# A change to a kernel

A Trainium2 kernel in Tile for eight cores. Each change is traced through the code before it is run; then its result is given, and at the end why.

## The inputs

From the reference program:

~~~python
kernel_name = 'mk_seq_postln_d1_jaxref_r8_f0b7d1'
~~~

The reference program's inputs, by name, type and shape, before any split over the cores:

~~~text
L0_attn_w: bfloat16 [16, 256, 128]
L0_attn_Wq: bfloat16 [128, 128]
L0_attn_Wk: bfloat16 [128, 128]
L0_attn_Wv: bfloat16 [128, 128]
L0_attn_Wr: bfloat16 [128, 128]
L0_attn_u_bias: bfloat16 [16, 8]
L0_attn_v_bias: bfloat16 [16, 8]
L0_ffn_Wg: bfloat16 [128, 8]
L0_ffn_bg: bfloat16 [8]
L0_ffn_W1: bfloat16 [8, 128, 512]
L0_ffn_b1: bfloat16 [8, 512]
L0_ffn_W2: bfloat16 [8, 512, 128]
L0_ffn_b2: bfloat16 [8, 128]
~~~

## The kernel

This version passes the check below.

~~~python
import numpy as np
import ml_dtypes
import concourse.tile as tile
import concourse.bass as bass
from concourse import mybir
from concourse.replica_groups import get_cc_xor_peer_info
BF = mybir.dt.bfloat16
F32 = mybir.dt.float32
ACT = mybir.ActivationFunctionType
ALU = mybir.AluOpType
AX = mybir.AxisListType
C = 16
A = 16
ML = 48
NB = C + 1
MW = ML + NB
TOFF = 240
TW = 496
def _r(pos):
    inv = 1.0 / 10000.0 ** (np.arange(0, 128, 2) / 128.0)
    pos = np.asarray(pos, dtype=np.float64)
    e = np.zeros((128, pos.size))
    e[0::2] = np.sin(inv[:, None] * pos)
    e[1::2] = np.cos(inv[:, None] * pos)
    return e
def _tables():
    tl = np.arange(-(256 - C), 0)
    tu = np.arange(C + 1, 256)
    SL = np.concatenate([_r(255 - c + tl) for c in range(C)], 0)
    SU = np.concatenate([_r(tu - c - 257) for c in range(C)], 0)
    VL = np.linalg.svd(SL, full_matrices=False)[2][:ML]
    VU = np.linalg.svd(SU, full_matrices=False)[2][:ML]
    BL = (SL @ VL.T).reshape(C, 128, ML)
    BU = (SU @ VU.T).reshape(C, 128, ML)
    coef = np.zeros((128, C, 2, MW))
    e = np.arange(NB)
    for c in range(C):
        coef[:, c, 0, :ML] = BL[c]
        coef[:, c, 0, ML:] = _r(255 - c + e) * (e <= c)
        coef[:, c, 1, :NB] = _r(e - c - 257) * (e >= c + 2)
        coef[:, c, 1, NB:] = BU[c]
    T = np.zeros((128, TW))
    T[:ML, tl + TOFF] = VL
    T[ML + e, e + TOFF] = 1.0
    T[MW + np.arange(ML)[:, None], tu[None, :] + TOFF] = VU
    T[MW + ML, :] = 1.0
    return coef.reshape(128, C * 2 * MW).astype(ml_dtypes.bfloat16), T.astype(ml_dtypes.bfloat16)
def input_shard_spec():
    return {"L0_attn_w": (("core_a", "core_b", "hbm"), None, None)}
def kernel(tc, ins, outs):
    nc = tc.nc
    x, out = ins["L0_attn_w"], outs[0]
    coef_np, T_np = _tables()
    ident_np = np.eye(128)
    hm_np = ((np.arange(128)[:, None] // 8) % 4 == np.arange(4)[None, :]).astype(np.float32)
    cst_np = np.concatenate([ident_np.astype(ml_dtypes.bfloat16), hm_np.view(ml_dtypes.bfloat16), T_np], 1)
    one_d = nc.inline_tensor(np.ones((1, 256), ml_dtypes.bfloat16), name="one_c")
    sel_d = nc.inline_tensor(np.repeat(np.eye(8), 128, axis=1).astype(ml_dtypes.bfloat16), name="sel_c")
    coef_d = nc.inline_tensor(coef_np, name="coef_c")
    cst_d = nc.inline_tensor(cst_np, name="cst_c")
    SC = float(1.0 / np.sqrt(8.0).astype(np.float32))
    with tc.sbuf_pool(name="cst", bufs=1) as cp, tc.sbuf_pool(name="wk", bufs=2) as wk, \
            tc.psum_pool(name="ps", bufs=3) as ps, tc.psum_pool(name="pm", bufs=2) as pm:
        xq = cp.tile([128, 2, 2, 128], BF, name="xq")
        xn = cp.tile([128, 4, 128], BF, name="xn")
        wn = cp.tile([128, 4, 128], BF, name="wn")
        cst = cp.tile([128, 136], BF, name="cst")
        TTt = cp.tile([128, TW], BF, name="TTt")
        coef = cp.tile([128, C * 2 * MW], BF, name="coef")
        uv = cp.tile([128, 2], BF, name="uv")
        nc.sync.dma_start(out=xq[:], in_=x.rearrange("b (p t) d -> p b t d", t=2))
        nc.scalar.dma_start(out=cst[:], in_=cst_d[:, 0:136])
        nc.gpsimd.dma_start(out=wn[:, 0, :], in_=ins["L0_attn_Wq"][:, :])
        nc.sync.dma_start(out=wn[:, 1, :], in_=ins["L0_attn_Wr"][:, :])
        nc.sync.dma_start(out=uv[:, 1:2], in_=ins["L0_attn_v_bias"].rearrange("h (d o) -> (h d) o", o=1))
        nc.gpsimd.dma_start(out=uv[:, 0:1], in_=ins["L0_attn_u_bias"].rearrange("h (d o) -> (h d) o", o=1))
        nc.scalar.preload_act_table_set("natural_log_exp_and_others")
        nc.sync.dma_start(out=coef[:, 0:16 * MW], in_=coef_d[:, 0:16 * MW])
        nc.sync.dma_start(out=wn[:, 2, :], in_=ins["L0_attn_Wk"][:, :])
        nc.sync.dma_start(out=wn[:, 3, :], in_=ins["L0_attn_Wv"][:, :])
        nc.sync.dma_start(out=coef[:, 16 * MW:32 * MW], in_=coef_d[:, 16 * MW:32 * MW])
        nc.sync.dma_start(out=TTt[:], in_=cst_d[:, 136:136 + TW])
        w1 = cp.tile([128, 8, 512], BF, name="w1")
        w1b = cp.tile([128, 8, 512], BF, name="w1b")
        w1p = cp.tile([128, 8, 512], BF, name="w1p")
        for e in range(0, 8, 2):
            nc.sync.dma_start(out=w1[:, e:e + 2, :], in_=ins["L0_ffn_W1"][e:e + 2].rearrange("e d f -> d e f"))
            nc.sync.dma_start(out=w1b[:, e:e + 2, :], in_=ins["L0_ffn_W1"][e:e + 2, 127:128, :].rearrange("e o f -> o e f").broadcast_to([128, 2, 512]))
        nc.sync.dma_start(out=w1p[127:128, :, :], in_=ins["L0_ffn_b1"].rearrange("(o e) f -> o e f", o=1))
        x1ms = [cp.tile([128, 256], BF, name=f"x1m{I}") for I in range(2)]
        for t in x1ms:
            nc.sync.dma_start(out=t[127:128, :], in_=one_d[:, :])
        nc.sync.dma_start(out=xn[:], in_=x.rearrange("b (n p) d -> p (b n) d", p=128))
        wg = cp.tile([128, 8], BF, name="wg")
        nc.sync.dma_start(out=wg[:], in_=ins["L0_ffn_Wg"][:, :])
        bg = cp.tile([128, 8], BF, name="bg")
        nc.sync.dma_start(out=bg[:], in_=ins["L0_ffn_bg"].rearrange("(o e) -> o e", o=1).broadcast_to([128, 8]))
        sel = cp.tile([8, 8, 128], BF, name="sel")
        nc.sync.dma_start(out=sel[:], in_=sel_d[:, :].rearrange("k (e m) -> k e m", e=8))
        w2 = cp.tile([128, 8, 4, 128], BF, name="w2")
        for e in range(8):
            nc.sync.dma_start(out=w2[:, e, :, :], in_=ins["L0_ffn_W2"][e].rearrange("(g f) d -> f g d", f=128))
        ident = cst[:, 0:128]
        hm = cst[:, 128:136].bitcast(F32)
        TT = TTt
        wz = cp.tile([128, 512], BF, name="wz")
        nc.vector.memset(wz[:], 0.0)
        def warm(bank, k):
            for _ in range(k):
                nc.tensor.matmul(bank, wz[:, 0:128], wz[:], start=True, stop=True)
        WT = cp.tile([128, 2 * C + 1, 128], BF, name="WT")
        nc.vector.memset(WT[:, :, MW:128], 0.0)
        WTf = WT[:].rearrange("p c m -> p (c m)")
        qxv = cp.tile([128, 4, 2, 258], BF, name="qxv")
        nc.vector.memset(qxv[:, :, :, 256:258], 0.0)
        vx = cp.tile([128, 4, 16, 9], BF, name="vx")
        nc.gpsimd.memset(vx[:, :, :, 8:9], 1.0)
        onec = cp.tile([128, 1], BF, name="onec")
        nc.gpsimd.memset(onec[:], 1.0)
        eps = cp.tile([128, 1], F32, name="eps")
        nc.gpsimd.memset(eps[:], 1e-5)
        mh = cp.tile([128, 2], F32, name="mh")
        nc.gpsimd.memset(mh[:], -0.5)
        b2 = cp.tile([128, 128], BF, name="b2")
        nc.gpsimd.memset(b2[:], 0.0)
        nc.sync.dma_start(out=b2[0:8, :], in_=ins["L0_ffn_b2"][:, :])
        xg = cp.tile([128, 8, 128], BF, name="xg")
        rzs = cp.tile([128, 2, 2, 16, 1], F32, name="rzs")
        gbs = [cp.tile([128, 2, 128], BF, name=f"gb{I}") for I in range(2)]
        for g in gbs:
            nc.gpsimd.memset(g[:], 0.0)
        ev = [cp.tile([128 if k == 0 else 64, 8, 256], BF, name=f"ev{k}") for k in range(3)]
        for t in ev:
            nc.gpsimd.memset(t[:], 0.0)
        order = tc.manual_schedule(engines={mybir.EngineType.PE, mybir.EngineType.Activation, mybir.EngineType.DVE})
        order.__enter__()
        pq = pm.tile([128, 512], F32, name="pq", tag="m")
        warm(pq[:], 5)
        xT = cp.tile([128, 512], BF, name="xT")
        for b in range(2):
            pt = ps.tile([128, 2, 1024], BF, name="pt", tag="s")
            for t in range(2):
                nc.tensor.transpose(pt[:, 0, t * 128:(t + 1) * 128], xq[:, b, t, :], ident)
            dst = xT[:, b * 256:(b + 1) * 256].rearrange("p (i t) -> p t i", t=2)
            src = pt[:, 0, 0:256].rearrange("p (t i) -> p t i", t=2)
            if b:
                nc.scalar.copy(dst, src)
            else:
                nc.vector.tensor_copy(dst, src)
        wT = cp.tile([128, 4, 128], BF, name="wT")
        pw = ps.tile([128, 2, 512], BF, name="pw", tag="s")
        for i in range(2):
            nc.tensor.transpose(pw[:, 0, i * 128:(i + 1) * 128], wn[:, i, :], ident)
        nc.vector.tensor_copy(wT[:, 0:2, :], pw[:, 0, 0:256].rearrange("p (a b) -> p a b", a=2))
        bT = cp.tile([128, 2], F32, name="bT")
        nc.vector.tensor_copy(bT[:], uv[:])
        n = 4 * MW
        def rel_mm(gp):
            pr = ps.tile([128, 2, 512], F32, name="pr", tag="s")
            for k in range(2):
                g = 2 * gp + k
                nc.tensor.matmul(pr[:, k, 0:n], wT[:, 1, :], coef[:, g * n:(g + 1) * n], start=True, stop=True)
            return pr
        def rel_out(gp, pr):
            dst = WT[:, 8 * gp:8 * gp + 8, 0:MW].rearrange("p (k l) m -> p k l m", k=2)
            nc.scalar.copy(dst, pr[:, :, 0:n].rearrange("p k (l m) -> p k l m", m=MW))
        nc.tensor.matmul(pq[:], wT[:, 0, :], xT[:], start=True, stop=True)
        pr0 = rel_mm(0)
        pr1 = rel_mm(1)
        pk = pm.tile([128, 512], F32, name="pk", tag="m")
        pw2 = pk[:].bitcast(BF)
        for i in range(2):
            nc.tensor.transpose(pw2[:, i * 128:(i + 1) * 128], wn[:, 2 + i, :], ident)
        qv = cp.tile([128, 512], BF, name="qv")
        nc.vector.tensor_scalar(qv[:], pq[:], bT[:, 1:2], None, ALU.add)
        rel_out(0, pr0)
        rel_out(1, pr1)
        nc.scalar.copy(wT[:, 2:4, :], pw2[:, 0:256].rearrange("p (a b) -> p a b", a=2))
        pr2 = rel_mm(2)
        rel_out(2, pr2)
        for s in range(4):
            nc.vector.tensor_scalar(qxv[:, s, :, 0:256], qv[:].rearrange("p (b i) -> p b i", b=2), hm[:, s:s + 1], None, ALU.mult)
        kT = cp.tile([128, 512], BF, name="kT")
        nc.tensor.matmul(pk[:], wT[:, 2, :], xT[:], start=True, stop=True)
        nc.scalar.copy(kT[:], pk[:])
        pr3 = rel_mm(3)
        rel_out(3, pr3)
        qu = cp.tile([128, 512], BF, name="qu")
        nc.vector.tensor_scalar(qu[:], pq[:], bT[:, 0:1], None, ALU.add)
        qxu = cp.tile([128, 4, 2, 256], BF, name="qxu")
        PH = cp.tile([128, A, 4, 8, C], BF, name="PH")
        qxf = qxv[:].rearrange("p s b i -> p (s b) i")
        def features(c4, wide, engs):
            if wide:
                t = [ps.tile([128, 2, 512], F32, name="pf", tag="s") for _ in range(2)]
                bank = [t[g // 2][:, g % 2, :] for g in range(4)]
            else:
                t = [ps.tile([128, 2, 512], F32, name="pf", tag="s")] + [pm.tile([128, 512], F32, name="pf1", tag="m") for _ in range(2)]
                bank = [t[0][:, 0, :], t[0][:, 1, :], t[1][:], t[2][:]]
            warm(bank[0], 1)
            for ci in range(4):
                c = 4 * c4 + ci
                for lu in range(2):
                    for g in range(4):
                        o = bank[g].rearrange("p (m k a) -> p m k a", k=4, a=16)[:, :, ci, :]
                        w0 = c * 256 + lu * (128 - ML)
                        nc.tensor.matmul(o, WTf[32 * g:32 * g + 32, w0:w0 + 128],
                                         qxf[32 * g:32 * g + 32, :, c + lu:c + lu + 241:16], start=(lu == 0), stop=(lu == 1))
            groups = [(0, 2, t[0]), (2, 4, t[1])] if wide else [(0, 2, t[0]), (2, 3, t[1]), (3, 4, t[2])]
            for k, (lo, hi, tt) in enumerate(groups):
                dst = PH[:, :, lo:hi, :, 4 * c4:4 * c4 + 4].rearrange("p a g m c -> p (g m) c a")
                if hi - lo == 2:
                    src = tt[:].rearrange("p g (m k a) -> p (g m) k a", k=4, a=16)
                else:
                    src = tt[:].rearrange("p (m k a) -> p m k a", k=4, a=16)
                if engs[k]:
                    nc.scalar.copy(dst, src)
                else:
                    nc.vector.tensor_copy(dst, src)
        features(0, True, (1, 0))
        features(1, False, (1, 0, 1))
        for s in range(4):
            eng = nc.vector if s < 2 else nc.gpsimd
            eng.tensor_scalar(qxu[:, s], qu[:].rearrange("p (b i) -> p b i", b=2), hm[:, s:s + 1], None, ALU.mult)
        features(2, True, (1, 0))
        features(3, False, (1, 0, 0))
        xnv = xn[:].rearrange("p (b n) d -> p b n d", b=2)
        Ps = [cp.tile([128, 2, 32, 128], BF, name=f"P{I}") for I in range(2)]
        og = [cp.tile([128, 2, 128] if k == 0 else [128, 1, 128], BF, name=f"og{k}") for k in range(3)]
        def scores(I, k, single=False, mid=None):
            Q, J = 2 * I + k // 2, k % 2
            h0 = (Q % 2) * 64
            if single:
                t = [ps.tile([128, 2, 512], F32, name="s", tag="s")] + [pm.tile([128, 512], F32, name="s1", tag="m") for _ in range(2)]
                bank = [t[0][:, 0, :], t[0][:, 1, :], t[1][:], t[2][:]]
            else:
                t = [ps.tile([128, 2, 512], F32, name="s", tag="s") for _ in range(2)]
                bank = [t[g // 2][:, g % 2, :] for g in range(4)]
            sv = [v.rearrange("p (m i) -> p m i", i=64) for v in bank]
            for b in range(2):
                for g in range(4):
                    o = sv[g].rearrange("p (s b) i -> p s b i", b=2)[:, :, b, :]
                    nc.tensor.matmul(o, kT[32 * g:32 * g + 32, b * 256 + J * 128:b * 256 + J * 128 + 128],
                                     qxu[32 * g:32 * g + 32, :, b, 64 * Q:64 * Q + 64], start=(b == 0), stop=False, skip_group_check=True)
            for gp in range(2):
                for ia in range(4):
                    a = 4 * Q + ia
                    off = 128 * J - 16 * a + TOFF
                    for g in (2 * gp, 2 * gp + 1):
                        nc.tensor.matmul(sv[g][:, :, ia * 16:ia * 16 + 16], TT[:, off:off + 128], PH[:, a, g, :, :],
                                         start=False, stop=(ia == 3), skip_group_check=True)
                if gp == 0 and mid:
                    mid()
                if gp and single:
                    for k in range(2):
                        nc.scalar.activation(Ps[I][:, J, 16 + k * 8:24 + k * 8, h0:h0 + 64], t[1 + k][:].rearrange("p (m i) -> p m i", i=64), ACT.Exp, scale=SC)
                else:
                    nc.scalar.activation(Ps[I][:, J, gp * 16:gp * 16 + 16, h0:h0 + 64], t[gp][:].rearrange("p g (m i) -> p (g m) i", i=64), ACT.Exp, scale=SC)
        def shifted_w1(k):
            nc.vector.tensor_tensor(w1p[0:127, 2 * k:2 * k + 2, :], w1[0:127, 2 * k:2 * k + 2, :], w1b[0:127, 2 * k:2 * k + 2, :], ALU.subtract)
        def rows_in_range():
            rf = rzs[:].rearrange("p i b h o -> p (i b h o)")
            ok = cp.tile([128, 64], F32, name="ok")
            nc.gpsimd.tensor_scalar(ok[:], rf, 1e-30, None, ALU.is_ge)
            ok2 = cp.tile([128, 64], F32, name="ok2")
            nc.gpsimd.tensor_scalar(ok2[:], rf, 1e9, None, ALU.is_le)
            okb = cp.tile([128, 64], BF, name="okb")
            nc.gpsimd.tensor_tensor(okb[:], ok[:], ok2[:], ALU.mult)
            pz = pm.tile([128, 64], F32, name="pz1", tag="m")
            nc.tensor.matmul(pz[0:1, :], onec[:], okb[:], start=True, stop=True)
            cnt = cp.tile([1, 1], F32, name="cnt")
            nc.vector.tensor_reduce(cnt[:], pz[0:1, :], AX.X, ALU.add)
            flag = cp.tile([1, 1], mybir.dt.int32, name="flag")
            nc.vector.tensor_scalar(flag[:], cnt[:], 9000.0, None, ALU.is_lt)
            return flag
        def row_max():
            MX = cp.tile([64, 2, 64], F32, name="MX")
            for a in range(A):
                pa = wk.tile([128, 4, 2, 4, C], BF, name="pa")
                for b in range(2):
                    nc.vector.tensor_copy(pa[:, :, b], PH[:, a, :, b::2, :])
                qa = wk.tile([128, 2, 4, C], BF, name="qa")
                for b in range(2):
                    nc.vector.tensor_copy(qa[:, b], qxu[:, :, b, 16 * a:16 * a + 16])
                for g in range(4):
                    pn = pm.tile([128, 2, 256], F32, name="pn", tag="m")
                    for b in range(2):
                        nc.tensor.matmul(pn[0:64, b, :], pa[:, g, b].rearrange("p s c -> p (s c)"), TT[:, TOFF - 16 * a:TOFF - 16 * a + 256], start=True, stop=False, skip_group_check=True)
                        nc.tensor.matmul(pn[0:64, b, :], qa[32 * g:32 * g + 32, b].rearrange("p s c -> p (s c)"), kT[32 * g:32 * g + 32, b * 256:b * 256 + 256],
                                         start=False, stop=True, skip_group_check=True)
                    nc.vector.tensor_reduce(MX[:, :, 4 * a + g], pn[0:64], AX.X, ALU.max)
            mxb = cp.tile([64, 128], BF, name="mxb")
            nc.vector.tensor_scalar(mxb[:], MX[:].rearrange("p b m -> p (b m)"), -1.0, None, ALU.mult)
            pt = pm.tile([128, 64], BF, name="ptm", tag="m")
            nc.tensor.transpose(pt[:], mxb[:], ident[0:64, 0:64])
            mT = cp.tile([128, 64], BF, name="mT")
            nc.vector.tensor_copy(mT[:], pt[:])
            for b in range(2):
                for s in range(4):
                    nc.sync.dma_start(out=PH[MW + ML:MW + ML + 1, :, :, 2 * s + b, :].rearrange("o a g c -> o (a g) c"),
                                      in_=mT[64 * b:64 * b + 64, 16 * s:16 * s + 16])
        class Half:
            def __init__(self, I):
                self.I = I
                self.hs = {}
                self.x1T = cp.tile([128, 256], BF, name=f"x1T{I}")
                self.gt = cp.tile([128, 2, 8], F32, name=f"gt{I}")
                self.acc = [cp.tile([128, 128], F32, name=f"acc{I}{b}") for b in range(2)]
            def attn(self, g):
                I = self.I
                if g == 0:
                    self.o = pm.tile([128, 2, 16, 9], F32, name="o", tag="m")
                o = self.o
                for s in range(4):
                    for b in range(2):
                        for J in range(2):
                            nc.tensor.matmul(o[:, b, 4 * g + s, :], Ps[I][:, J, g * 8 + s * 2 + b, :], vx[:, b * 2 + J, 4 * g + s, :], start=(J == 0), stop=(J == 1))
            def mix(self):
                I, o = self.I, self.o
                rz = rzs[:, I]
                nc.vector.reciprocal(rz, o[:, :, :, 8:9])
                y = wk.tile([128, 2, 128], F32, name="y")
                nc.vector.tensor_tensor(y[:].rearrange("p b (h d) -> p b h d", d=8), o[:, :, :, 0:8], rz.broadcast_to([128, 2, 16, 8]), ALU.mult)
                nc.vector.tensor_tensor(y[:], y[:], xnv[:, :, I, :], ALU.add)
                self.x1 = wk.tile([128, 2, 128], BF, name="x1")
                self.y = [y[:, b, :] for b in range(2)]
            def mix_apply(self):
                self.apply(self.x1, self.y)
            def stats(self, y, act=False):
                n = len(y)
                st = wk.tile([128, 2, 6], F32, name="st")
                self.mv = mv = wk.tile([128, 2, 2], F32, name="mv")
                self.rs = rs = wk.tile([128, 2], F32, name="rs")
                for b in range(n):
                    nc.vector.bn_stats(st[:, b, :], y[b])
                for b in range(n):
                    nc.vector.bn_aggr(mv[:, b, :], st[:, b, :])
                if act:
                    nc.scalar.activation(rs[:, 0:n], mv[:, 0:n, 1], ACT.Ln, bias=eps[:])
                    nc.scalar.activation(rs[:, 0:n], rs[:, 0:n], ACT.Exp, scale=-0.5)
                else:
                    nc.vector.tensor_scalar(rs[:, 0:n], mv[:, 0:n, 1], 1e-5, None, ALU.add)
                    nc.gpsimd.tensor_tensor(rs[:, 0:n], rs[:, 0:n], mh[:, 0:n], ALU.pow)
            def apply(self, dst, y):
                for b in range(len(y)):
                    nc.vector.tensor_scalar(dst[:, b, :], y[b], self.mv[:, b, 0:1], self.rs[:, b:b + 1], ALU.subtract, ALU.mult)
            def turn(self):
                self.x1m = x1ms[self.I]
                self.pt = ps.tile([128, 2, 512], F32, name="pt2", tag="s")
                pt = self.pt[:, 0, 0:128].bitcast(BF)
                for b in range(2):
                    nc.tensor.transpose(pt[:, b * 128:(b + 1) * 128], self.x1[:, b, :], ident)
                if self.I:
                    nc.vector.tensor_copy(self.x1T[:].rearrange("p (b t i) -> p b t i", t=2, b=2), pt.rearrange("p (b i t) -> p b t i", b=2, t=2))
                else:
                    nc.vector.tensor_copy(self.x1T[:].rearrange("p (t b i) -> p t b i", t=2, b=2), pt.rearrange("p (b i t) -> p t b i", b=2, t=2))
                nc.vector.tensor_copy(self.x1m[0:127, :], self.x1T[0:127, :])
            def logits(self):
                t = self.pt[:, 1, 0:16] if self.I else pm.tile([128, 16], F32, name="pl", tag="m")[:]
                pl = t.rearrange("p (b e) -> p b e", b=2)
                for b in range(2):
                    nc.tensor.matmul(pl[:, b, :], self.x1T[:, b * 128:(b + 1) * 128], wg[:], start=True, stop=True)
                lg = wk.tile([128, 2, 8], F32, name="lg")
                nc.vector.tensor_tensor(lg[:], pl, bg[:].unsqueeze(1).broadcast_to([128, 2, 8]), ALU.add)
                m8 = wk.tile([128, 2, 8], F32, name="m8")
                for b in range(2):
                    nc.vector.max(m8[:, b, :], lg[:, b, :])
                d = wk.tile([128, 2, 8], F32, name="d")
                nc.vector.tensor_tensor(d[:], lg[:], m8[:, :, 0:1].broadcast_to([128, 2, 8]), ALU.subtract)
                self.ex = wk.tile([128, 2, 8], F32, name="ex")
                nc.scalar.activation(self.ex[:], d[:], ACT.Exp)
                self.mk = wk.tile([128, 2, 8], F32, name="mk")
                nc.vector.tensor_tensor(self.mk[:], lg[:], m8[:, :, 1:2].broadcast_to([128, 2, 8]), ALU.is_ge)
            def gates(self):
                ex, mk = self.ex, self.mk
                self.gb = gb = gbs[self.I]
                sm = wk.tile([128, 2, 1], F32, name="sm")
                nc.vector.tensor_reduce(sm[:], ex[:], AX.X, ALU.add)
                nc.vector.reciprocal(sm[:], sm[:])
                nc.vector.tensor_tensor(mk[:], ex[:], mk[:], ALU.mult)
                nc.vector.tensor_tensor(self.gt[:], mk[:], sm[:].broadcast_to([128, 2, 8]), ALU.mult)
                nc.vector.tensor_copy(gb[:, :, 0:8], self.gt[:])
            def turn_gates(self):
                if self.I:
                    t = ps.tile([128, 2, 512], F32, name="pg", tag="s")
                    self.pg, self.pr = t[:, 0, 0:128].bitcast(BF), t[:, 1, 0:256].rearrange("p (b d) -> p b d", b=2)
                else:
                    t = pm.tile([128, 512], F32, name="pg", tag="m")
                    self.pg, self.pr = t[:, 0:128].bitcast(BF), t[:, 256:512].rearrange("p (b d) -> p b d", b=2)
                for b in range(2):
                    nc.tensor.transpose(self.pg[:, b * 128:(b + 1) * 128], self.gb[:, b, :], ident)
                self.gT = wk.tile([128, 256], BF, name="gT")
                nc.vector.tensor_copy(self.gT[:], self.pg)
            def start(self, o, b, stop):
                nc.tensor.matmul(o, self.x1T[:, b * 128:(b + 1) * 128], ident, start=True, stop=False, skip_group_check=not stop)
                nc.tensor.matmul(o, self.gT[:, b * 128:(b + 1) * 128], b2[:], start=False, stop=stop, skip_group_check=not stop)
            def init(self):
                for b in range(1 if self.I else 2):
                    self.start(self.pr[:, b, :], b, True)
                    nc.vector.tensor_copy(self.acc[b][:], self.pr[:, b, :])
            def scale(self):
                t = ps.tile([128, 8, 128], F32, name="bc", tag="s")
                for e in range(8):
                    nc.tensor.matmul(t[:, e, :], sel[:, e, :], self.gT[0:8, 128:256], start=True, stop=True)
                nc.vector.tensor_tensor(xg[:], t[:], self.x1m[:, 128:256].unsqueeze(1).broadcast_to([128, 8, 128]), ALU.mult)
            def up(self, n):
                hp = ps.tile([128, 8, 128], F32, name="hp", tag="s")
                if self.I:
                    for e in range(2):
                        for f in range(4):
                            src = xg[:, n % 4 * 2 + e, :] if n >= 4 else self.x1m[:, 0:128]
                            nc.tensor.matmul(hp[:, 4 * e + f, :], w1p[:, n % 4 * 2 + e, f * 128:(f + 1) * 128], src, start=True, stop=True)
                else:
                    for f in range(4):
                        nc.tensor.matmul(hp[:, 2 * f:2 * f + 2, :], w1p[:, n, f * 128:(f + 1) * 128], self.x1m[:], start=True, stop=True)
                hs = self.hs[n] if n in self.hs else wk.tile([128, 8, 128], BF, name="hs", bufs=6)
                nc.scalar.activation(hs[:], hp[:], ACT.Relu)
                self.hs[n] = hs
            def down(self, n):
                hs = self.hs.pop(n)
                if self.I and n >= 4:
                    if n == 4:
                        self.accp = pm.tile([128, 128], F32, name="accp", tag="m")
                        self.start(self.accp[:], 1, False)
                    for k in range(8):
                        nc.tensor.matmul(self.accp[:], hs[:, k, :], w2[:, n % 4 * 2 + k // 4, k % 4, :], start=False, stop=(n == 7 and k == 7), skip_group_check=True)
                    return
                yp = pm.tile([128, 2, 128], F32, name="yp", tag="m")
                for k in range(2):
                    e = n * 2 + k if self.I else n
                    for f in range(4):
                        nc.tensor.matmul(yp[:, k, :], hs[:, 4 * k + f if self.I else 2 * f + k, :], w2[:, e, f, :], start=(f == 0), stop=(f == 3))
                for k in range(2):
                    b, e = (0, n * 2 + k) if self.I else (k, n)
                    nc.vector.scalar_tensor_tensor(self.acc[b][:], yp[:, k, :], self.gt[:, b, e:e + 1], self.acc[b][:], ALU.mult, ALU.add)
        H0, H1 = Half(0), Half(1)
        for k in range(4):
            scores(0, k, k % 2 == 1)
            if k == 0:
                pv = pm.tile([128, 512], F32, name="pv", tag="m")
                for i in range(4):
                    nc.tensor.matmul(pv[:, i * 128:(i + 1) * 128], xT[:, i * 128:(i + 1) * 128], wT[:, 3, :], start=True, stop=True)
                nc.vector.tensor_copy(vx[:, :, :, 0:8], pv[:].rearrange("p (n h d) -> p n h d", n=4, d=8))
            shifted_w1(k)
        scores(1, 0)
        for g in range(4):
            H0.attn(g)
        H0.mix()
        H0.stats(H0.y)
        H0.mix_apply()
        scores(1, 1)
        scores(1, 2, True)
        scores(1, 3, mid=H0.turn)
        H0.up(0)
        H1.attn(0)
        H0.logits()
        H1.attn(1)
        H0.up(1)
        H0.gates()
        H1.attn(2)
        H0.up(2)
        H0.turn_gates()
        H1.attn(3)
        H0.init()
        H1.mix()
        H0.up(3)
        H0.down(0)
        H1.stats(H1.y)
        H0.up(4)
        H0.down(1)
        H0.up(5)
        H0.down(2)
        H1.mix_apply()
        H0.up(6)
        H0.down(3)
        H1.turn()
        H0.up(7)
        H0.down(4)
        H1.up(0)
        H1.logits()
        H0.down(5)
        flag = rows_in_range()
        H1.gates()
        H1.up(1)
        H0.down(6)
        H1.turn_gates()
        H0.down(7)
        H1.init()
        H1.up(2)
        H1.scale()
        def finish(k):
            y = [[H0.acc[0][:], H0.acc[1][:]], [H1.acc[0][:]], [H1.accp[:]] if k == 2 else None][k]
            H = H1 if k else H0
            H.stats(y, True)
            return lambda: H.apply(og[k], y)
        def redo():
            row_max()
            for I in range(2):
                for k in range(4):
                    scores(I, k)
            for H in (H0, H1):
                for g in range(4):
                    H.attn(g)
                H.mix()
                H.stats(H.y, True)
                H.mix_apply()
                H.turn()
                H.logits()
                H.gates()
                H.turn_gates()
                H.init()
                H.hs = {}
                if H is H0:
                    for n in range(8):
                        H0.up(n)
                        H0.down(n)
                    finish(0)()
            H1.scale()
            for n in range(3):
                H1.up(n)
            rest(False)
        def rest(first):
            for n in range(8):
                H1.down(n)
                if n + 3 < 8:
                    H1.up(n + 3)
                if n == 0 and first or n in (3, 7):
                    apply = finish((n + 1) // 4)
                if n == 1 and first or n in (4, 7):
                    apply()
        fv = nc.values_load(flag[0:1, 0:1], engines=[mybir.EngineType.PE, mybir.EngineType.Activation, mybir.EngineType.DVE, mybir.EngineType.SP], min_val=0, max_val=1)
        with tc.If(fv, preferred_fallthrough_block=False) as cond:
            hs = dict(H1.hs)
            redo()
            H1.hs = hs
        with cond.Else():
            rest(True)
        order.__exit__(None, None, None)
        ov = out.rearrange("(r b) (n i t) d -> n b i r (t d)", r=8, n=2, t=2)
        def send(cc, k):
            dst = ev[k]
            parts = [(dst[:], og[k][:].rearrange("p b d -> p (b d)"))] if k == 0 else \
                [(dst[:, :, 128 * t:128 * t + 128], og[k][64 * t:64 * t + 64, 0, :]) for t in range(2)]
            for arm in tc.SwitchCoreId([mybir.EngineType.Pool]):
                rank = arm.logical % 8
                if rank:
                    peer = get_cc_xor_peer_info(arm.logical, rank, node_id_4=arm.node_id_4)
                    for d, o in parts:
                        cc.remote_dma(d[:, rank, :], o, remote_sem=cc.sems[k],
                                      pid=peer.peer_pid, routing_id=peer.peer_routing_id, dma_engine_mask=peer.peer_dma_mask)
                else:
                    if k == 0:
                        cc.wait_entry_barrier(synchronizes=[])
                    total = 0
                    for r in range(1, 8):
                        total += bin(get_cc_xor_peer_info(arm.logical + r, r, node_id_4=arm.node_id_4).peer_dma_mask).count("1")
                    cc.wait_inc(cc.sems[k], total * len(parts), acquire=[dst[:]])
        def store(k):
            if k == 0:
                for b in range(2):
                    nc.sync.dma_start(out=ov[0, b, :, 0], in_=og[0][64 * b:64 * b + 64].rearrange("p t d -> p (t d)"))
                for b in range(2):
                    nc.sync.dma_start(out=ov[0, b, :, 1:8], in_=ev[0][64 * b:64 * b + 64, 1:8, :])
            else:
                for t in range(2):
                    nc.sync.dma_start(out=ov[1, k - 1, :, 0, 128 * t:128 * t + 128], in_=og[k][64 * t:64 * t + 64, 0, :])
                nc.sync.dma_start(out=ov[1, k - 1, :, 1:8], in_=ev[k][:, 1:8, :])
        with tc.collective(replica_groups=[list(range(8))], shared_outs=[t[:] for t in ev], sems=3) as cc:
            for k in range(3):
                send(cc, k)
                store(k)
~~~

## The check

Each version is built for the chip and then run in the instruction-level simulator with its race detector on. The run must end, and the outputs must be finite and agree with the reference within bounds. A version can fail by a data race, a semaphore race, a deadlock, NaN or inf, wrong values, a read of memory that it has not written, or a refusal by the build. The simulator fills memory that was never written with NaN and refuses most reads of bytes that still belong to an earlier tile. Tile gives a tile its slot at its first write; tiles of one tag take their slots in the order in which the code first writes them, while other ready work may be reordered; a deadlock over slots is found when the kernel is built. The race detector takes semaphore waits and drains, with what follows from them, as order. Queue order serves between TensorE's matmuls and transposes, except in the row-tile case below; on another engine it does not order a compute instruction's write after an earlier compute instruction's read, whatever the distance. It also counts as data races, when nothing orders them, two engines on one PSUM bank and 32-partition quadrant, reads included; two matmuls from different row tiles of one tiling mode into one bank and quadrant; and two Pool instructions in which different Q7 cores both read or both write the same 16 partitions, the cores being counted from each operand's start partition. A wait on an engine's compute instruction covers its earlier compute instructions. Most reads of SBUF or PSUM bytes last written under another tensor's name are refused, padding included.

## Change 1, to the kernel above

~~~diff
--- before.py
+++ after.py
@@ -271,7 +271,7 @@
             cnt = cp.tile([1, 1], F32, name="cnt")
             nc.vector.tensor_reduce(cnt[:], pz[0:1, :], AX.X, ALU.add)
             flag = cp.tile([1, 1], mybir.dt.int32, name="flag")
-            nc.vector.tensor_scalar(flag[:], cnt[:], 9000.0, None, ALU.is_lt)
+            nc.vector.tensor_scalar(flag[:], cnt[:], 8191.5, None, ALU.is_lt)
             return flag
         def row_max():
             MX = cp.tile([64, 2, 64], F32, name="MX")
@@ -305,7 +305,8 @@
                 self.hs = {}
                 self.x1T = cp.tile([128, 256], BF, name=f"x1T{I}")
                 self.gt = cp.tile([128, 2, 8], F32, name=f"gt{I}")
-                self.acc = [cp.tile([128, 128], F32, name=f"acc{I}{b}") for b in range(2)]
+                self.gT = cp.tile([128, 256], BF, name=f"gT{I}")
+                self.acc = [cp.tile([128, 128], F32, name=f"acc{I}{b}") for b in range(2 - I)]
             def attn(self, g):
                 I = self.I
                 if g == 0:
@@ -389,7 +390,6 @@
                     self.pg, self.pr = t[:, 0:128].bitcast(BF), t[:, 256:512].rearrange("p (b d) -> p b d", b=2)
                 for b in range(2):
                     nc.tensor.transpose(self.pg[:, b * 128:(b + 1) * 128], self.gb[:, b, :], ident)
-                self.gT = wk.tile([128, 256], BF, name="gT")
                 nc.vector.tensor_copy(self.gT[:], self.pg)
             def start(self, o, b, stop):
                 nc.tensor.matmul(o, self.x1T[:, b * 128:(b + 1) * 128], ident, start=True, stop=False, skip_group_check=not stop)
~~~

### Trace

1. The diff, hunk by hunk.
   - In `rows_in_range`, the threshold on `cnt` goes from 9000.0 to 8191.5. It touches only `flag`, int32 [1,1].
   - In `Half.__init__`, `self.gT` becomes a `cp` tile per half, `gT0` and `gT1`, [128,256] BF.
   - In the same hunk `acc` shrinks to `range(2 - I)`, so H1 holds only `acc10`.
   - In `turn_gates`, the `wk` allocation of tag `gT` (two slots) goes. The copy from `self.pg` now writes the persistent tile.

2. Which arm runs? `okb` is 0 or 1 over [128, 64]. The matmul with `onec` gives at most 128 per column, and `tensor_reduce` over 64 columns gives at most 8192, exact in fp32. Before, 8192 < 9000 made `flag` 1 always, so `redo()` always ran. Now 8192 < 8191.5 is false and `flag` is 0, while one bad row gives 8191 and `flag` 1. Both values fit `min_val=0, max_val=1`. All 64 columns of `rzs` are written by `H0.mix` and `H1.mix` before the count. With row sums in normal range the Else arm now runs, and the earlier check says nothing about its results.

3. Does the Else arm use Python state that `redo()` replaced while being traced first? `redo()` sets `x1m` and `gb` to the same tiles again and rebinds `H.hs`, `o`, `y`, `x1`, `mv`, `rs`, `pt`, `ex`, `mk`, `pg`, `pr`, `accp`, and formerly `gT`. `rest(True)` reads:
   - `H1.hs`, restored by `H1.hs = hs` with keys 0, 1, 2;
   - `accp`, allocated anew at n == 4 in this arm;
   - `mv`/`rs`, written anew by each `finish` before its `apply`;
   - `gT`, through `self.start(self.accp[:], 1, False)`.
   With the old `wk` tile, `H1.gT` in Else would name the tile written only inside the If. With `gT1` it is one tile, written by the main `H1.turn_gates()` before the branch. This closes.

4. Trips of `rest(True)`.
   - n=0: down(0) pops main `hs[0]`, up(3), `finish(0)` on both H0 accumulators.
   - n=1: down(1), up(4) from `xg`, filled by the main `H1.scale()`; `apply` into `og[0]`.
   - n=3: down(3), up(6), `finish(1)` on `H1.acc[0]`.
   - n=4: down(4) starts `accp`, no stop; up(7); `apply` into `og[1]`.
   - n=7: the last matmul has stop at k=7, then `finish(2)` and `apply` into `og[2]`.
   All three `og` tiles are written.

5. Slots of `hs`: `bufs=6`. Main H1 tiles 0..2 stay live through the If arm because Else reads them, leaving three. In redo, H0 alternates up and down, one live. H1 holds three, and each down precedes the next up. Three slots suffice, and this structure is unchanged.

6. Who writes `acc11`, and does anything read it? `init` runs `range(1 if self.I else 2)`, so b=0 for H1. `down` uses `(0, n * 2 + k)` for H1, and n ≥ 4 returns early. `finish` names `H1.acc[0]`. No index 1 remains.

7. Ordering of the persistent `gT`. The main copy is on VectorE; readers are `start` and `scale` on TensorE. Redo's rewrite comes after them, and Tile tracks that write-after-read. `gT0` and `gT1` are separate, so H1 does not meet H0's readers. Shape, dtype and partitions are as before; `self.gT[0:8, 128:256]` stays in range.

8. Main-path values now reach the output; are they right? Row MW+ML = 113 of `TT` is one, so `PH[113]` must be zero. The second matmul per c starts at column c·256+80: 48 zero columns, then 65 real ones landing at rows 48..112, so row 113 receives zero columns. The single form of `scores` puts t[1] at 16:24 and t[2] at 24:32, matching groups 2 and 3. `stats` without act adds 1e-5 and raises to `mh` = -0.5, the same inverse root as the Ln/Exp form. H0's eight downs all precede the branch.

9. Engines that the kernel's own lines use in the Else arm: TensorE, ScalarE and VectorE, since `stats(y, True)` avoids Pool. All three are in the `values_load` list. PSUM tags: `hp` on `s`; `yp` and `accp` on `m`. From n=4 only `accp` holds a slot of `m`. No slot cycle appears.

10. Space falls: two 512-byte `gT` slots move from `wk` to `cp`, and one 512-byte `acc` goes.

11. No fault was found. The riskiest access is the Else arm's read of `H1.gT` in `start`, closed by `self.gT = cp.tile([128, 256], BF, name=f"gT{I}")` with the main `H1.turn_gates()` as writer. What remains is that the Else arm and main-path results are newly exercised. The forecast is a pass.

Verdict before the run: it passes the check (chance of passing: 88 in 100).

### Result

The version passed the check.

## Why change 1 passed

A near version read memory that it had not written, or went out of bounds:

~~~text
concourse.bass_interp.WorkerFailure: Worker process crashed during simulation: 1 (exit code 1), 2 (exit code 1), 3 (exit code 1), 4 (exit code 1), 5 (exit code 1), 6 (exit code 1), 7 (exit code 1), 8 (exit code 1)
Worker 1 raised RuntimeError: Attempt to read data for sbuf tensor gT_2195 (id: 166) accessed memory that's potentially conflicting with
- gT_1045 (line 392, id: 95)
(The other workers' errors are in this exception's `raised`, and on stderr.)
~~~

From that version to this one:

~~~diff
--- before.py
+++ after.py
@@ -306,5 +306,6 @@
                 self.x1T = cp.tile([128, 256], BF, name=f"x1T{I}")
                 self.gt = cp.tile([128, 2, 8], F32, name=f"gt{I}")
-                self.acc = [cp.tile([128, 128], F32, name=f"acc{I}{b}") for b in range(2)]
+                self.gT = cp.tile([128, 256], BF, name=f"gT{I}")
+                self.acc = [cp.tile([128, 128], F32, name=f"acc{I}{b}") for b in range(2 - I)]
             def attn(self, g):
                 I = self.I
@@ -390,5 +391,4 @@
                 for b in range(2):
                     nc.tensor.transpose(self.pg[:, b * 128:(b + 1) * 128], self.gb[:, b, :], ident)
-                self.gT = wk.tile([128, 256], BF, name="gT")
                 nc.vector.tensor_copy(self.gT[:], self.pg)
             def start(self, o, b, stop):
~~~

The place most likely to break was `H1.gT`, read after the branch. With 8191.5, a full count of 8192 gives `flag` 0, so the Else arm's `rest(True)` runs. At `n == 4` it calls `self.start(self.accp[:], 1, False)`, which reads `self.gT`.

`redo()` is traced first, and its `turn_gates` runs inside the If. In the near version that call executed `self.gT = wk.tile([128, 256], BF, name="gT")`, rebinding the attribute to a tile written only in the If arm. `H1.hs = hs` restored the hidden tiles but not `gT`. The Else arm, when taken, therefore read a tile never written in that run, over bytes last written under another tile's name. The message says this: a read of `gT_2195` conflicts with `gT_1045`. That these are redo's H1 tile and an earlier `gT` in the same slot is likely, since the ids are not mapped to calls.

Here `self.gT = cp.tile([128, 256], BF, name=f"gT{I}")` makes one tile per half, written by the main `H1.turn_gates()` before the branch. The deciding rule is the check's: most reads of SBUF or PSUM bytes last written under another tensor's name are refused, and the matmul's read of `gT` in `start` is among them. That is the checker's rule; the Python rebinding comes from the code.

On a chip. No chip run of this version is shown, and a pass in the simulator leaves that open.

The trace in hindsight. The forecast was right. Step 3 decided it, naming the old tile written only in the If arm. Step 2's count holds: 128 × 64 = 8192, above 8191.5. Step 5 holds: in `rest`, down(n) precedes up(n + 3), so at most three of redo's tiles stay live, which with the main three equals `bufs=6`. Step 8's group check agrees with the code: t[1] goes to 16:24, t[2] to 24:32. Step 10's sum holds: 256 × 2 = 512 bytes for `gT`, 128 × 4 = 512 for `acc11`. The pass settles the doubt left in step 11 about the newly run main path.

To carry over. When a change lets the second arm of a runtime branch run, check every Python attribute that tracing the first arm rebinds and the second arm reads: its tile must be written on the path actually taken.
